# A change to a kernel

A Trainium2 kernel in raw Bass. Each change is traced through the code before it is run; then its result is given, and at the end why.

## The inputs

The reference program's inputs, by name, type and shape:

~~~text
x: float32 [128, 128, 512]
adj: float32 [128, 128]
L0_gnn_Wq: float32 [512, 512]
L0_gnn_bq: float32 [512]
L0_gnn_Wk: float32 [512, 512]
L0_gnn_bk: float32 [512]
L0_gnn_Wv: float32 [512, 512]
L0_gnn_bv: float32 [512]
L0_gnn_Wo: float32 [512, 512]
L0_gnn_bo: float32 [512]
L1_gnn_Wq: float32 [512, 512]
L1_gnn_bq: float32 [512]
L1_gnn_Wk: float32 [512, 512]
L1_gnn_bk: float32 [512]
L1_gnn_Wv: float32 [512, 512]
L1_gnn_bv: float32 [512]
~~~

## The kernel

This version passes the check below. Parts that the changes do not touch are left out, as marked.

~~~python
from contextlib import ExitStack
import concourse.bass as bass
from concourse import mybir
F32 = mybir.dt.float32
F32R = mybir.dt.float32r
ALU = mybir.AluOpType
ACT = mybir.ActivationFunctionType
P = 128
NODES = 128
D = 512
H = 8
HD = D // H
HB = 4
HALVES = H // HB
NC = D // P
GB = 2
T = GB * NODES
SCALE = 1.0 / 8.0
EPS = 1e-5
SQ = 32
BLK = P // SQ
MASKED = -1000000000.0
BIG = 3.0e38
WEIGHTS = ["q0", "k0", "v0", "o0", "q1", "k1", "v1"]
N_STAGE = 6
DVE_W = 2
FIRST_W = 6
assert HD * 2 == P and NC * 2 == H and HB == NC
def adj_resnorm_kernel(nc, x_tok, x_feat, adj, wts, biases, out):
    G = x_feat.shape[0]
    def live(group):
        return not isinstance(group, int) or 0 <= group < G
    with ExitStack() as ctx:
        def sb(name, shape, dt=F32):
            return ctx.enter_context(nc.sbuf_tensor(name, shape, dt))
        def ps(name, shape):
            return ctx.enter_context(nc.psum_tensor(name, shape, F32))
        def sem(name):
            return ctx.enter_context(nc.semaphore(name))
# ... lines 40 to 50 left out
        x1_res = sb("x1_res", [P, GB, D])
        prob = [sb(f"prob{b}", [P, HALVES, HB, NODES]) for b in range(GB)]
        blocks_t = sb("blocks_t", [P, BLK, HALVES, HB, SQ])
        prob_t = [sb(f"prob_t{b}", [P, BLK, HALVES, HB, SQ]) for b in range(GB)]
# ... lines 55 to 58 left out
        x1_turned = [place.rearrange("p (n c t) -> p n c t", n=BLK, c=NC)
                     for place in (prob_t[1][:].rearrange("p n i h q -> p (n i h q)")[:, :D], y[:, 1, :])]
        xt_raw = y[:].rearrange("p b (c n) -> p (b c) n", n=T)
        at1 = [s[:].rearrange("p i h n -> p (i h n)")[:, :D] for s in prob]
        ident = sb("ident", [P, P])
        mask = [sb(f"mask{l}", [P, NODES]) for l in range(2)]
        bo_row = sb("bo_row", [P, D])
        bv1_row = sb("bv1_row", [P, D])
# ... lines 67 to 80 left out
        ps_proj = [ps(f"ps_proj{i}", [P, 512]) for i in range(2)]
        ps_score = [[ps(f"ps_score{b}{i}", [P, HB, NODES]) for i in range(HALVES)] for b in range(GB)]
        ps_att = ps("ps_att", [P, 512])
        ps_turn = ps("ps_turn", [P, NC, P])
        staged = [sem(f"staged{i}") for i in range(N_STAGE)]
        w_hi_set = sem("w_hi_set")
        w_lo_set = sem("w_lo_set")
        small_in = sem("small_in")
        consts_set = sem("consts_set")
        dve_passed = sem("dve_passed")
        sp_passed = sem("sp_passed")
        mask_step = sem("mask_step")
        ident_set = sem("ident_set")
        bv_split = sem("bv_split")
        bv_wo_done = sem("bv_wo_done")
        bo_set = sem("bo_set")
# ... lines 97 to 119 left out
        att_done = [sem(f"att_done{l}") for l in range(2)]
        at_hi_set = sem("at_hi_set")
        at_lo_set = sem("at_lo_set")
        wo_done = sem("wo_done")
        at1_set = sem("at1_set")
        back_done = sem("back_done")
        sum_set = [sem(f"sum_set{l}") for l in range(2)]
        stats_set = [sem(f"stats_set{l}") for l in range(2)]
        mean_set = [sem(f"mean_set{l}") for l in range(2)]
# ... lines 129 to 135 left out
        x1_res_set = sem("x1_res_set")
        def need(eng, semaphore, value):
            if not isinstance(value, int) or value > 0:
                eng.wait_ge(semaphore, value)
        def steps(eng, phase_a, phase_b, last_steps, between=None):
            for g in range(3):
                phase_a(g)
                if g == 0 and between:
                    between()
                phase_b(g)
            with eng.Fori(3, G) as g:
                phase_a(g)
                phase_b(g)
            last_steps()
        def emptied(g, u):
            def of_layer(l, group, i):
                if i < 4:
                    return (q_lo_set if i < 2 else k_raw_set)[l], group * 2 + i % 2 + 1
                return v_set[l], group * 2 + i - 3
# ... lines 155 to 159 left out
        def need_bank(eng, g, u):
            for back in range(2, 14, 2):
                s, n = (g, u - back) if u >= back else (g - 1, u - back + 14)
                if isinstance(s, int) and s < 0:
                    return
                last = emptied(s, n)
                if last:
                    eng.wait_ge(*last)
                    return
        def k_block(part, i, e):
            return part[e * HD:(e + 1) * HD, :, 2 * i:2 * i + 2, e, :]
        def k_source(e):
            return k_raw[e * HD:(e + 1) * HD].rearrange("p c (b n) -> p b c n", b=GB)
        def x0_half(part, half):
            return part[:, half * NC // 2:(half + 1) * NC // 2, :]
        def x1_part(part, b):
            return part[1][:, :, b * NODES:(b + 1) * NODES].rearrange("p c (n t) -> p c n t", n=BLK)
        block = ctx.enter_context(nc.Block())
        @block.sync
        def _(sp):
# ... lines 180 to 191 left out
            def phase_a(g):
                if live(g - 1):
                    carry_x1(g - 1, 0)
                if live(g - 2):
                    carry_blocks(1, g - 2, 0)
                if live(g - 1):
                    carry_x1(g - 1, 1)
                if live(g) and not (isinstance(g, int) and g == 0):
                    need(sp, ln_set[0], g * 2)
                    sp.dma_start(x_res[:], x_tok[g]).then_inc(x_in, 16)
                if live(g - 2):
                    carry_blocks(1, g - 2, 1)
                    store(g - 2, 0)
            def carry_blocks(l, group, b):
                if l == 0 and live(group - 2):
                    sp.wait_ge(att_done[1], (group - 2) * 2 + b + 1)
                elif l == 1 and live(group + 1):
                    sp.wait_ge(att_done[0], (group + 1) * 2 + b + 1)
                else:
                    need(sp, att_done[l], group * 2 + b - 1)
                sp.sem_inc(sp_passed, 1)
                m = group + 1 if l == 1 else group - 1
                if b == 1 and live(m) and (l == 1 or not live(group - 2)):
                    sp.wait_ge(x1_hi_set, m * 2 + 1)
                    sp.sem_inc(sp_passed, 1)
                    sp.wait_ge(x1_lo_set, m * 2 + 1)
                    sp.sem_inc(sp_passed, 1)
                sp.wait_ge(blocks_set[l], group * 4 + 2 * b + 2)
                for n in range(BLK):
                    sp.dma_start(prob_t[b][:, n].rearrange("p e c q -> p (e c q)"),
                                 blocks_t[n * SQ:(n + 1) * SQ].rearrange("p n e c q -> p n (e c q)")
                                 ).then_inc(probt_in[l], 16)
            def carry_x1(m, b):
                if b == 0:
                    sp.wait_ge(att_done[0], m * 2 + 2)
                    sp.sem_inc(sp_passed, 1)
                sp.wait_ge(x1_blocks_set, m * 2 + b + 1)
                for n in range(BLK):
                    sp.dma_start(x1_turned[b][:, n].rearrange("p c t -> p (c t)"),
                                 x1_blocks[b][n * SQ:(n + 1) * SQ].rearrange("p (n k) -> p n k", n=BLK)
                                 ).then_inc(x1t_in[b], 16)
            def load_raw(g, half):
                need(sp, x0_hi_set, g * 2)
                need(sp, x0_lo_set, g * 2)
                sp.sem_inc(sp_passed, 1)
                if live(g - 2):
                    sp.wait_ge(x1_hi_set, (g - 1) * 2)
                    sp.sem_inc(sp_passed, 1)
                    sp.wait_ge(x1_lo_set, (g - 1) * 2)
                    sp.sem_inc(sp_passed, 1)
                if live(g - 3):
                    sp.wait_ge(y_out[half], (g - 2) * 16)
                    sp.sem_inc(sp_passed, 1)
                sp.dma_start(x0_half(xt_raw, half), x0_half(x_feat[g], half)).then_inc(raw_in[half], 16)
            def store(j, b):
                sp.wait_ge(ln_set[1], j * 2 + b + 1)
                sp.dma_start(out[j, b], y[:, b, :]).then_inc(y_out[b], 16)
            def phase_b(g):
                y_unused = not live(g - 2)
                if y_unused and live(g + 1):
                    load_raw(g + 1, 0)
                    load_raw(g + 1, 1)
                if live(g):
                    carry_blocks(0, g, 0)
                if not y_unused and live(g + 1):
                    load_raw(g + 1, 0)
                if live(g):
                    carry_blocks(0, g, 1)
                if live(g - 2):
                    store(g - 2, 1)
                if not y_unused and live(g + 1):
                    load_raw(g + 1, 1)
            def last_steps():
                carry_x1(G - 1, 0)
                carry_x1(G - 1, 1)
                carry_blocks(1, G - 2, 0)
                carry_blocks(1, G - 2, 1)
                store(G - 2, 0)
                carry_blocks(1, G - 1, 0)
                store(G - 2, 1)
                carry_blocks(1, G - 1, 1)
                store(G - 1, 0)
                store(G - 1, 1)
            for g in range(3):
                phase_a(g)
# ... lines 277 to 286 left out
        def _(pe):
            def project_t(l, ps_out, w, chunks, done):
                for i, m in enumerate(chunks):
                    cols = slice(m * P, m * P + P)
                    for c in range(NC):
                        parts = [(w_hi[w], xt_hi[l]), (w_hi[w], xt_lo[l]), (w_lo[w], xt_hi[l])]
                        for n, (wp, xp) in enumerate(parts):
                            last = pe.matmul(ps_out[:, i * T:(i + 1) * T], wp[:, c, cols], xp[:, c, :],
                                             start=(c == 0 and n == 0), stop=(c == NC - 1 and n == 2))
                last.then_inc(done, 1)
            def project(ps_out, hi, lo, w, done):
                for c in range(NC):
                    parts = [(hi(c), w_hi[w]), (hi(c), w_lo[w]), (lo(c), w_hi[w])]
                    for n, (xp, wp) in enumerate(parts):
                        last = pe.matmul(ps_out[:, :], xp, wp[:, c, :],
                                         start=(c == 0 and n == 0), stop=(c == NC - 1 and n == 2))
                last.then_inc(done, 1)
            def unit(l, g, u, group, i):
                need_bank(pe, g, u)
                bank = ps_proj[u % 2]
                if i < 4:
                    project_t(l, bank, ("q" if i < 2 else "k") + str(l), (2 * (i % 2), 2 * (i % 2) + 1), qk_done[l])
                else:
                    tok = slice((i - 4) * NODES, (i - 3) * NODES)
                    project(bank, lambda c: xt_hi[l][:, c, tok], lambda c: xt_lo[l][:, c, tok], f"v{l}", v_done[l])
            def scores(l, group, b, banks_free, count):
                pe.wait_ge(q_lo_set[l], group * 2 + 2)
                pe.wait_ge(k_lo_even_set[l], group * 2 + 2)
                pe.wait_ge(k_lo_odd_set[l], group * 2 + 2)
                tok = slice(b * NODES, (b + 1) * NODES)
                for i in range(HALVES):
                    need(pe, banks_free, count + 2 * b + i + 1)
                    for c in (2 * i, 2 * i + 1):
                        ps_pair = ps_score[b][i][:, 2 * (c % 2):2 * (c % 2) + 2, :]
                        parts = [(q_hi, k_hi), (q_hi, k_lo), (q_lo, k_hi)]
                        for n, (qp, kp) in enumerate(parts):
                            last = pe.matmul(ps_pair, qp[:, c, tok], kp[:, b, c], start=(n == 0), stop=(n == 2))
                    last.then_inc(score_done[l], 1)
            def attend(l, group, b):
                pe.wait_ge(probt_in[l], (group * 2 + b + 1) * 16 * BLK)
                pe.wait_ge(v_set[l], group * 2 + b + 1)
                for c in range(NC):
                    for e in range(2):
                        h = 2 * c + e
                        last = pe.matmul(ps_att[e * HD:(e + 1) * HD, c * NODES:(c + 1) * NODES],
                                         v[l][b][:, h * HD:(h + 1) * HD], prob_t[b][:, :, h // HB, h % HB, :],
                                         start=True, stop=True)
                last.then_inc(att_done[l], 1)
            def wo(group, b):
                pe.wait_ge(at_hi_set, group * 2 + b + 1)
                pe.wait_ge(at_lo_set, group * 2 + b + 1)
                need_bank(pe, group, 12 + b)
                project(ps_proj[b], lambda c: at_hi[:, c, :], lambda c: at_lo[:, c, :], "o0", wo_done)
            def transpose_back(j, b):
                pe.wait_ge(at1_set, j * 2 + b + 1)
                need(pe, sum_set[1], j * 2 + b)
                for c in range(NC):
                    last = pe.transpose(ps_turn[:, c, :], at1[b][:, c * NODES:(c + 1) * NODES], ident[:])
                last.then_inc(back_done, 1)
            def phase_a(g):
                j, m = g - 2, g - 1
                att, proj = live(j), live(g)
                def layer0_unit(i):
                    if proj:
                        if i == 0:
                            pe.wait_ge(x0_hi_set, g * 2 + 2)
                            pe.wait_ge(x0_lo_set, g * 2 + 2)
                        if isinstance(g, int) and g == 0 and i % 2 == 0:
                            pe.wait_ge(w_hi_set, i + 2)
                            pe.wait_ge(w_lo_set, i + 2)
                        unit(0, g, i, g, i)
                if att:
                    free = (masked_set[0], m * 4) if live(m) else (masked_set[1], j * 4 - 4)
                    scores(1, j, 0, *free)
                    scores(1, j, 1, *free)
                if live(m):
                    wo(m, 1)
                layer0_unit(0)
                layer0_unit(1)
                layer0_unit(2)
                layer0_unit(3)
                if att:
                    if live(m):
                        need(pe, at_hi_set, g * 2)
                        need(pe, at_lo_set, g * 2)
                    else:
                        need(pe, at1_set, j * 2)
                    attend(1, j, 0)
                layer0_unit(4)
                if att:
                    transpose_back(j, 0)
                layer0_unit(5)
                if att:
                    pe.wait_ge(at1_set, j * 2 + 1)
                    attend(1, j, 1)
            def phase_b(g):
                j, m = g - 2, g - 1
                att, proj = live(g), live(m)
                def layer1_unit(i):
                    if proj:
                        if i == 0:
                            pe.wait_ge(x1_hi_set, m * 2 + 2)
                            pe.wait_ge(x1_lo_set, m * 2 + 2)
                        if isinstance(g, int) and g == 1 and i == 0:
                            pe.wait_ge(w_hi_set, 2 * len(WEIGHTS))
                            pe.wait_ge(w_lo_set, 2 * len(WEIGHTS))
                        unit(1, g, 6 + i, m, i)
                if att:
                    free = (masked_set[1], j * 4) if live(j) else (masked_set[0], g * 4 - 4)
                    scores(0, g, 0, *free)
                if live(j):
                    transpose_back(j, 1)
                if att:
                    scores(0, g, 1, *free)
                layer1_unit(0)
                layer1_unit(1)
                layer1_unit(2)
                layer1_unit(3)
                layer1_unit(4)
                if att:
                    if isinstance(g, int) and g == 0:
                        pe.wait_ge(bo_set, 1)
                    if live(j):
                        pe.wait_ge(at1_set, j * 2 + 2)
                    else:
                        need(pe, at_hi_set, g * 2)
                        need(pe, at_lo_set, g * 2)
                    attend(0, g, 0)
                layer1_unit(5)
                if att:
                    wo(g, 0)
                    attend(0, g, 1)
            def last_steps():
                j, m = G - 2, G - 1
                def layer1_unit(i):
                    unit(1, G, 6 + i, m, i)
# ... lines 423 to 431 left out
                pe.wait_ge(at_lo_set, G * 2)
                attend(1, j, 0)
                layer1_unit(3)
                transpose_back(j, 0)
                attend(1, j, 1)
                layer1_unit(4)
                transpose_back(j, 1)
                scores(1, m, 0, masked_set[1], m * 4 - 4)
                scores(1, m, 1, masked_set[1], m * 4 - 4)
                layer1_unit(5)
                for b in range(GB):
                    pe.wait_ge(at1_set, m * 2 + b)
                    attend(1, m, b)
                    transpose_back(m, b)
            def bias_product():
                pe.wait_ge(ident_set, 2)
                pe.wait_ge(bv_split, 2)
                pe.wait_ge(w_hi_set, FIRST_W + 2)
                pe.wait_ge(w_lo_set, FIRST_W + 2)
                project(ps_att, lambda c: at_hi[:, c, :], lambda c: at_lo[:, c, :], "o0", bv_wo_done)
            steps(pe, phase_a, phase_b, last_steps, bias_product)
        @block.scalar
        def _(act):
# ... lines 455 to 463 left out
            def weight_high(i):
                n, half = halves[i]
                act.wait_ge(staged[i % N_STAGE], 16 * (i // N_STAGE + 1))
                act.wait_ge(w_hi_set, i)
                act.activation(w_hi[n][:, 2 * half:2 * half + 2, :].rearrange("p c n -> p (c n)"),
                               stage[i % N_STAGE], ACT.Copy).then_inc(w_hi_set, 1)
            for i in range(DVE_W, FIRST_W):
                weight_high(i)
            act.wait_ge(small_in, 16 * 9)
            def zero_k():
                act.wait_ge(zeros_set, 1)
                for part in (k_hi, k_lo):
                    for b in range(GB):
                        act.activation(part[:, b].rearrange("p c e n -> p (c e n)"), x1[:].rearrange("p b n -> p (b n)"),
                                       ACT.Copy).then_inc(zeros_set, 1)
            def qk_out(l, u, group, i, taken_by, times, split_by, halves_split):
                act.wait_ge(qk_done[l], group * 4 + i + 1)
# ... lines 481 to 485 left out
                for n in range(2):
# ... lines 487 to 494 left out
                    last = act.activation(dst, src, ACT.Identity, bias=bias[:, m:m + 1])
                last.then_inc((q_hi_set if i < 2 else k_raw_set)[l], 1)
            def v_out(l, u, group, b, used_by, times):
                act.wait_ge(v_done[l], group * 2 + b + 1)
                need(act, att_done[used_by], times)
                act.activation(v[l][b][:], ps_proj[u % 2][:, :], ACT.Copy).then_inc(v_set[l], 1)
            def exps(l, group, b, i):
                act.wait_ge(masked_set[l], group * 4 + 2 * b + i + 1)
                for n in range(HB):
                    last = act.activation(prob[b][:, i, n, :], prob[b][:, i, n, :], ACT.Exp,
                                          bias=neg_max[l][b][:, i, n:n + 1], scale=-1.0,
                                          accum_out=row_sum[l][b][:, i, n:n + 1])
                last.then_inc(exp_set[l], 1)
            def x1_high(m, b):
                act.wait_ge(x1t_in[b], (m + 1) * 16 * BLK)
                need(act, qk_done[1], m * 4)
                need(act, v_done[1], m * 2)
                act.activation(x1_part(xt_hi, b), x1_turned[b].rearrange("p n c t -> p c n t"), ACT.Copy
                               ).then_inc(x1_hi_set, 1)
            def at1_copy(j, b):
                act.wait_ge(att_done[1], j * 2 + b + 1)
                act.wait_ge(blocks_set[1], j * 4 + 2 * b + 2)
                act.activation(at1[b], ps_att[:], ACT.Copy).then_inc(at1_set, 1)
            def phase_a(g):
                j, m = g - 2, g - 1
                att, proj, xt = live(j), live(g), live(m)
                def q_or_k(i):
                    if proj:
                        l, last = (1, j) if att else (0, g - 1)
                        qk_out(0, i, g, i, l, last * 4 + 4,
                               *((0, g * 2 + 1) if i == 3 else (l, last * 2 + 2)))
                def at1_out(b):
                    if att:
                        at1_copy(j, b)
                def more_weights(i):
                    if isinstance(g, int) and g == 0:
                        weight_high(FIRST_W + 2 * i)
                        weight_high(FIRST_W + 2 * i + 1)
                if att:
                    exps(1, j, 0, 0)
                    exps(1, j, 0, 1)
                if att:
                    exps(1, j, 1, 0)
                q_or_k(0)
                if isinstance(g, int) and g == 0:
                    zero_k()
                if att:
                    exps(1, j, 1, 1)
                q_or_k(1)
                if xt:
                    x1_high(m, 0)
                more_weights(0)
                q_or_k(2)
                more_weights(1)
                q_or_k(3)
                more_weights(2)
                more_weights(3)
                at1_out(0)
                if xt:
                    x1_high(m, 1)
                if proj:
                    v_out(0, 4, g, 0, *((1, j * 2 + 1) if att else (0, g * 2 - 1)))
                    v_out(0, 5, g, 1, 0, g * 2)
            def phase_b(g):
                j, m = g - 2, g - 1
                att, proj = live(g), live(m)
                def q_or_k(i):
                    if proj:
                        l, last = (0, g) if att else (1, m - 1)
                        qk_out(1, 6 + i, m, i, l, last * 4 + 4,
                               *((1, m * 2 + 1) if i == 3 else (l, last * 2 + 2)))
                def at_high(b):
                    if att:
                        act.wait_ge(att_done[0], g * 2 + b + 1)
                        need(act, wo_done, g * 2 + b)
                        act.activation(at_hi[:].rearrange("p c n -> p (c n)"), ps_att[:], ACT.Copy
                                       ).then_inc(at_hi_set, 1)
                if live(j):
                    at1_copy(j, 1)
                if att:
                    exps(0, g, 0, 0)
                    exps(0, g, 0, 1)
                q_or_k(0)
                if att:
                    exps(0, g, 1, 0)
                q_or_k(1)
                if att:
                    exps(0, g, 1, 1)
                q_or_k(2)
                q_or_k(3)
                at_high(0)
                if proj:
                    v_out(1, 10, m, 0, *((0, g * 2 + 1) if att else (1, m * 2 - 1)))
                    v_out(1, 11, m, 1, 1, m * 2)
                at_high(1)
# ... lines 590 to 613 left out
        def _(dve):
# ... lines 615 to 624 left out
            def x0_high(group, half):
                need(dve, qk_done[0], group * 4)
                need(dve, v_done[0], group * 2)
                dve.wait_ge(raw_in[half], (group + 1) * 16)
                dve.tensor_copy(x0_half(xt_hi[0], half), x0_half(xt_raw, half)).then_inc(x0_hi_set, 1)
# ... lines 630 to 634 left out
            def constants():
                dve.tensor_scalar(mask[0][:], mask[0][:], -1.0, 1.0, ALU.mult, ALU.add).then_inc(mask_step, 1)
                dve.wait_ge(mask_step, 1)
                dve.tensor_scalar(mask[0][:], mask[0][:], MASKED / SCALE, None, ALU.mult).then_inc(mask_step, 1)
                dve.tensor_scalar(mask[1][:], mask[1][:], 0.0, MASKED / SCALE, ALU.is_equal, ALU.mult).then_inc(mask_step, 1)
                dve.wait_ge(mask_step, 3)
                dve.tensor_copy(at_hi[:], bv0_col[:].unsqueeze(2).to_broadcast([P, NC, NODES])).then_inc(bv_split, 1)
                dve.wait_ge(bv_split, 1)
                dve.tensor_tensor(at_lo[:], bv0_col[:].unsqueeze(2).to_broadcast([P, NC, NODES]),
                                  at_hi[:].bitcast(F32), ALU.subtract).then_inc(bv_split, 1)
                dve.wait_ge(zeros_set, 1 + 2 * GB)
            def mask_scores(l, group, b, halves=range(HALVES)):
                if 0 in halves:
                    if l == 0 and live(group - 2):
                        need(dve, back_done, (group - 2) * 2 + b + 1)
                    elif l == 1 and live(group + 1):
                        need(dve, blocks_set[0], (group + 1) * 4 + 2 * b + 2)
                    else:
                        need(dve, blocks_set[l], group * 4 + 2 * b - 2)
                        if l == 1:
                            need(dve, back_done, group * 2 + b - 1)
                for i in halves:
                    dve.wait_ge(score_done[l], group * 4 + 2 * b + i + 1)
                    dve.sem_inc(dve_passed, 1)
                    for n in range(HB):
                        last = dve.tensor_tensor_reduce(prob[b][:, i, n, :], ps_score[b][i][:, n, :], mask[l][:],
                                                        -SCALE, BIG, ALU.add, ALU.min,
                                                        neg_max[l][b][:, i, n:n + 1])
                    last.then_inc(masked_set[l], 1)
            def invert_sums(l, group, b):
                for i in range(HALVES):
                    dve.wait_ge(exp_set[l], group * 4 + 2 * b + i + 1)
                    dve.reciprocal(inv_sum[l][b][:, i, :], row_sum[l][b][:, i, :]).then_inc(inv_set[l], 1)
            def q_low(l, u, group, i):
                dve.wait_ge(q_hi_set[l], group * 2 + i + 1)
                for n in range(2):
                    m = 2 * i + n
                    last = dve.scalar_tensor_tensor(q_lo[:, m, :], ps_proj[u % 2][:, n * T:(n + 1) * T],
                                                    bq_col[l][:, m:m + 1], q_hi[:, m, :].bitcast(F32),
                                                    ALU.add, ALU.subtract)
                last.then_inc(q_lo_set[l], 1)
            def k_split(l, group, i):
                dve.wait_ge(k_raw_set[l], group * 2 + i + 1)
                for e in range(2):
                    hi, raw = k_block(k_hi, i, e), k_source(e)
                    dve.tensor_copy(hi, raw).then_inc(k_hi_set[l], 1)
                dve.wait_ge(k_hi_set[l], group * 4 + 2 * i + 2)
                dve.tensor_tensor(k_block(k_lo, i, 1), raw, hi.bitcast(F32), ALU.subtract).then_inc(k_lo_odd_set[l], 1)
            def statistics(l, group, b):
                done = group * 2 + b + 1
                row = (x_res if l == 0 else y)[:, b, :]
                dve.wait_ge(sum_set[l], done)
                dve.bn_stats(stats[l][:, b, :], row).then_inc(stats_set[l], 1)
                dve.wait_ge(stats_set[l], done)
                dve.sem_inc(dve_passed, 1)
                dve.bn_aggr(mean_var[l][:, b, :], stats[l][:, b, :]).then_inc(mean_set[l], 1)
                dve.wait_ge(mean_set[l], done)
                dve.tensor_scalar(var_eps[l][:, b:b + 1], mean_var[l][:, b, 1:2], EPS, None, ALU.add
                                  ).then_inc(eps_set[l], 1)
            def normalise(l, group, b):
                done = group * 2 + b + 1
                dve.wait_ge(rstd_set[l], done)
                if l == 0:
                    need(dve, x1_blocks_set, done - 2)
                    need(dve, x1_res_set, done - 2)
                src, dst = (x_res, x1) if l == 0 else (y, y)
                dve.tensor_scalar(dst[:, b, :], src[:, b, :], mean_var[l][:, b, 0:1], rstd[l][:, b:b + 1],
                                  ALU.subtract, ALU.mult).then_inc(ln_set[l], 1)
            def transpose_blocks(l, group, b, carried, times):
                need(dve, carried, times)
                if l == 1 and b == 0 and live(group + 1):
                    dve.wait_ge(x1t_in[0], (group + 2) * 16 * BLK)
                for i in range(HALVES):
                    dve.wait_ge(norm_set[l], group * 4 + 2 * b + i + 1)
                    dve.transpose(blocks_t[:, :, i].rearrange("p n h q -> p h n q"),
                                  prob[b][:, i].rearrange("p h (n k) -> p h n k", k=SQ)).then_inc(blocks_set[l], 1)
            def transpose_x1(m, b):
                if b == 0:
                    dve.wait_ge(probt_in[0], (m + 1) * 2 * 16 * BLK)
                else:
                    dve.wait_ge(x0_lo_set, m * 2 + 4 if live(m + 1) else G * 2)
# ... lines 716 to 720 left out
            def x1_low(m, b):
                dve.wait_ge(x1_hi_set, m * 2 + b + 1)
                dve.tensor_tensor(x1_part(xt_lo, b), x1_turned[b].rearrange("p n c t -> p c n t"),
                                  x1_part(xt_hi, b).bitcast(F32), ALU.subtract).then_inc(x1_lo_set, 1)
            def residual1(j, b):
                dve.wait_ge(back_done, j * 2 + b + 1)
                dve.wait_ge(x0_lo_set, j * 2 + 6 if live(j + 2) else G * 2)
                dve.wait_ge(x1t_in[1], (j + 2 if live(j + 1) else G) * 16 * BLK)
                dve.wait_ge(x1_lo_set, j * 2 + 4 if live(j + 1) else G * 2)
                if not isinstance(j, int) or j > 0:
                    dve.wait_ge(y_out[b], j * 16)
                dve.wait_ge(x1_res_set, j * 2 + b + 1)
                dve.tensor_tensor(y[:, b, :], ps_turn[:].rearrange("p c n -> p (c n)"), x1_res[:, b, :], ALU.add).then_inc(sum_set[1], 1)
            def at_low(g, b):
                dve.wait_ge(at_hi_set, g * 2 + b + 1)
                dve.tensor_tensor(at_lo[:].rearrange("p c n -> p (c n)"), ps_att[:],
                                  at_hi[:].rearrange("p c n -> p (c n)").bitcast(F32), ALU.subtract
                                  ).then_inc(at_lo_set, 1)
            def residual0(g, b):
                dve.wait_ge(wo_done, g * 2 + b + 1)
                dve.wait_ge(x_res_set, g + 1)
                dve.tensor_tensor(x_res[:, b, :], ps_proj[b][:, :], x_res[:, b, :], ALU.add).then_inc(sum_set[0], 1)
            def phase_a(g):
                j, m = g - 2, g - 1
                per = 2 * 16 * BLK
                def more_weights(i):
                    if isinstance(g, int) and g == 0:
                        weight_low(FIRST_W + 2 * i)
                        weight_low(FIRST_W + 2 * i + 1)
                if live(j):
                    mask_scores(1, j, 0, (0,))
                if live(m) and live(g):
                    x0_high(g, 1)
                if live(j):
                    mask_scores(1, j, 0, (1,))
                if live(m):
                    normalise(0, m, 0)
                    transpose_x1(m, 0)
                if live(j):
                    mask_scores(1, j, 1, (0,))
                    invert_sums(1, j, 0)
                    mask_scores(1, j, 1, (1,))
                if live(m):
                    residual0(m, 1)
                    statistics(0, m, 1)
                if live(g):
                    q_low(0, 0, g, 0)
                if live(j):
                    transpose_blocks(1, j, 0, *((probt_in[0], g * per) if live(m) else (probt_in[1], j * per)))
                if isinstance(g, int) and g == 0:
                    constants()
                if live(m):
                    normalise(0, m, 1)
                if live(g):
                    q_low(0, 1, g, 1)
                if live(m):
                    transpose_x1(m, 1)
                    x1_low(m, 0)
                more_weights(0)
                if live(j):
                    invert_sums(1, j, 1)
                if live(g):
                    k_split(0, g, 0)
                more_weights(1)
                if live(j):
                    transpose_blocks(1, j, 1, probt_in[1], j * per + per // 2)
                if live(g):
                    k_split(0, g, 1)
                more_weights(2)
                more_weights(3)
                if live(m):
                    x1_low(m, 1)
                if live(j):
                    residual1(j, 0)
                    statistics(1, j, 0)
                    normalise(1, j, 0)
            def phase_b(g):
                j, m = g - 2, g - 1
                per = 2 * 16 * BLK
                att = live(g)
                if att:
                    mask_scores(0, g, 0)
                    mask_scores(0, g, 1)
                    invert_sums(0, g, 0)
                if live(m):
                    q_low(1, 6, m, 0)
                if att:
                    transpose_blocks(0, g, 0, *((probt_in[1], j * per + per) if live(j) else (probt_in[0], g * per)))
                if live(m):
                    q_low(1, 7, m, 1)
                if att:
                    invert_sums(0, g, 1)
                if live(m):
                    k_split(1, m, 0)
                if att:
                    transpose_blocks(0, g, 1, probt_in[0], g * per + per // 2)
                if live(j):
                    residual1(j, 1)
                    statistics(1, j, 1)
                if att:
                    at_low(g, 0)
                if live(j):
                    normalise(1, j, 1)
                if live(m):
                    k_split(1, m, 1)
                if not isinstance(g, int) or g + 1 < G:
                    x0_high(g + 1, 0)
                if att:
                    residual0(g, 0)
                    statistics(0, g, 0)
                    at_low(g, 1)
            def last_steps():
# ... lines 833 to 848 left out
                q_low(1, 7, m, 1)
                transpose_blocks(1, j, 1, probt_in[1], j * per + per // 2)
                k_split(1, m, 0)
                k_split(1, m, 1)
                residual1(j, 0)
                statistics(1, j, 0)
                normalise(1, j, 0)
                mask_scores(1, m, 0)
                mask_scores(1, m, 1)
                residual1(j, 1)
                statistics(1, j, 1)
                invert_sums(1, m, 0)
                normalise(1, j, 1)
                transpose_blocks(1, m, 0, probt_in[1], m * per)
                invert_sums(1, m, 1)
                transpose_blocks(1, m, 1, probt_in[1], m * per + per // 2)
                for b in range(GB):
                    residual1(m, b)
                    statistics(1, m, b)
                    normalise(1, m, b)
            def add_bias_product():
                dve.wait_ge(w_lo_set, 2 * len(WEIGHTS))
                dve.wait_ge(bv_wo_done, 1)
                dve.tensor_tensor(bo_row[:], ps_att[:], bo_row[:], ALU.add).then_inc(bo_set, 1)
            for g in range(3):
                phase_a(g)
# ... lines 875 to 883 left out
        @block.gpsimd
        def _(pool):
            pool.memset(x1[:], 0.0).then_inc(zeros_set, 1)
            pool.memset(ident[:], 0.0).then_inc(ident_set, 1)
            pool.wait_ge(ident_set, 1)
            pool.affine_select(out=ident[:], in_=ident[:], compare_op=ALU.not_equal, fill=1.0, base=0,
                               pattern=[[-1, P]], channel_multiplier=1).then_inc(ident_set, 1)
            def x0_low(group, half):
                pool.wait_ge(x0_hi_set, group * 2 + half + 1)
                pool.tensor_tensor(x0_half(xt_lo[0], half), x0_half(xt_raw, half), x0_half(xt_hi[0], half).bitcast(F32),
                                   ALU.subtract).then_inc(x0_lo_set, 1)
            def inverse_deviation(l, group, b):
                done = group * 2 + b + 1
                pool.wait_ge(eps_set[l], done)
                need(pool, ln_set[l], done - 2)
                pool.tensor_tensor(rstd[l][:, b:b + 1], var_eps[l][:, b:b + 1], minus_half[:], ALU.pow
                                   ).then_inc(rstd_set[l], 1)
            def normalise_probs(l, group, b):
                for i in range(HALVES):
                    pool.wait_ge(inv_set[l], group * 4 + 2 * b + i + 1)
                    pool.tensor_tensor(prob[b][:, i], prob[b][:, i],
                                       inv_sum[l][b][:, i, :].unsqueeze(2).to_broadcast([P, HB, NODES]), ALU.mult
                                       ).then_inc(norm_set[l], 1)
            def k_low_even(l, group, i):
                pool.wait_ge(k_hi_set[l], group * 4 + 2 * i + 1)
                pool.tensor_tensor(k_block(k_lo, i, 0), k_source(0), k_block(k_hi, i, 0).bitcast(F32), ALU.subtract
                                   ).then_inc(k_lo_even_set[l], 1)
            def copy_x1(m, b):
                pool.wait_ge(ln_set[0], m * 2 + b + 1)
                need(pool, sum_set[1], m * 2 + b - 1)
                pool.tensor_tensor(x1_res[:, b, :], x1[:, b, :], bv1_row[:], ALU.add).then_inc(x1_res_set, 1)
            def phase_a(g):
                j, m = g - 2, g - 1
                if live(m) and live(g):
                    x0_low(g, 1)
                if live(j):
                    normalise_probs(1, j, 0)
                if live(m):
                    inverse_deviation(0, m, 1)
                if live(j):
                    normalise_probs(1, j, 1)
                if live(g):
                    k_low_even(0, g, 0)
                    k_low_even(0, g, 1)
                    pool.wait_ge(x_in, (g + 1) * 16)
                    if isinstance(g, int) and g == 0:
                        pool.wait_ge(bo_set, 1)
                    pool.tensor_tensor(x_res[:], x_res[:], bo_row[:].unsqueeze(1).to_broadcast([P, GB, D]), ALU.add
                                       ).then_inc(x_res_set, 1)
                if live(j):
                    inverse_deviation(1, j, 0)
            def phase_b(g):
                j, m = g - 2, g - 1
                if live(g):
                    normalise_probs(0, g, 0)
                    normalise_probs(0, g, 1)
                if live(m):
                    k_low_even(1, m, 0)
                if live(j):
                    inverse_deviation(1, j, 1)
                if live(m):
                    k_low_even(1, m, 1)
                    copy_x1(m, 0)
                    copy_x1(m, 1)
                if live(g):
                    if not isinstance(g, int) or g + 1 < G:
                        x0_low(g + 1, 0)
                    inverse_deviation(0, g, 0)
            def last_steps():
# ... lines 953 to 965 left out
                inverse_deviation(1, m, 1)
            pool.memset(minus_half[:], -0.5).then_inc(consts_set, 1)
            pool.wait_ge(consts_set, 1)
            x0_low(0, 0)
            x0_low(0, 1)
# ... lines 971 to 979 left out
def kernel(**inputs):
# ... lines 981 to 1003 left out
    aps = {n: nc.dram_tensor(n, a.shape, mybir.dt.from_np(a.dtype), kind="ExternalInput").ap()
           for n, a in arrays.items()}
    out = nc.dram_tensor("out", (groups, GB, NODES, D), F32, kind="ExternalOutput").ap()
# ... lines 1007 to 1011 left out
~~~

## The check

Each version is built for the chip and then run in the instruction-level simulator with its race detector on. The run must end, and the outputs must be finite and agree with the reference within bounds. A version can fail by a data race, a semaphore race, a deadlock, NaN or inf, wrong values, a read of memory that it has not written, or a refusal by the build. The simulator fills memory that was never written with NaN and refuses most reads of bytes that still belong to an earlier tile. The race detector takes semaphore waits and drains, with what follows from them, as order. Queue order serves between TensorE's matmuls and transposes, except in the row-tile case below; on another engine it does not order a compute instruction's write after an earlier compute instruction's read, whatever the distance. It also counts as data races, when nothing orders them, two engines on one PSUM bank and 32-partition quadrant, reads included; two matmuls from different row tiles of one tiling mode into one bank and quadrant; and two Pool instructions in which different Q7 cores both read or both write the same 16 partitions, the cores being counted from each operand's start partition. A wait on an engine's compute instruction covers its earlier compute instructions. Most reads of SBUF or PSUM bytes last written under another tensor's name are refused, padding included.

## Change 1, to the kernel above

~~~diff
--- before.py
+++ after.py
@@ -59,8 +59,11 @@
         x1_turned = [place.rearrange("p (n c t) -> p n c t", n=BLK, c=NC)
                      for place in (prob_t[1][:].rearrange("p n i h q -> p (n i h q)")[:, :D], y[:, 1, :])]
         xt_raw = y[:].rearrange("p b (c n) -> p (b c) n", n=T)
-        at1 = [s[:].rearrange("p i h n -> p (i h n)")[:, :D] for s in prob]
-        ident = sb("ident", [P, P])
+        prob_flat = [s[:].rearrange("p i h n -> p (i h n)") for s in prob]
+        at1 = [s[:, :D].rearrange("p (c n q) -> p c n q", n=BLK, q=SQ) for s in prob_flat]
+        at1_blocks = [s[:, D:] for s in prob_flat]
+        at1_turned = [s[:].rearrange("p n i h q -> p (n i h q)")[:, :D].rearrange("p (r c f) -> p r c f", r=BLK, c=NC)
+                      for s in prob_t]
         mask = [sb(f"mask{l}", [P, NODES]) for l in range(2)]
         bo_row = sb("bo_row", [P, D])
         bv1_row = sb("bv1_row", [P, D])
@@ -81,7 +84,6 @@
         ps_proj = [ps(f"ps_proj{i}", [P, 512]) for i in range(2)]
         ps_score = [[ps(f"ps_score{b}{i}", [P, HB, NODES]) for i in range(HALVES)] for b in range(GB)]
         ps_att = ps("ps_att", [P, 512])
-        ps_turn = ps("ps_turn", [P, NC, P])
         staged = [sem(f"staged{i}") for i in range(N_STAGE)]
         w_hi_set = sem("w_hi_set")
         w_lo_set = sem("w_lo_set")
@@ -90,7 +92,6 @@
         dve_passed = sem("dve_passed")
         sp_passed = sem("sp_passed")
         mask_step = sem("mask_step")
-        ident_set = sem("ident_set")
         bv_split = sem("bv_split")
         bv_wo_done = sem("bv_wo_done")
         bo_set = sem("bo_set")
@@ -122,7 +123,8 @@
         at_lo_set = sem("at_lo_set")
         wo_done = sem("wo_done")
         at1_set = sem("at1_set")
-        back_done = sem("back_done")
+        at1_blocks_set = sem("at1_blocks_set")
+        at1_in = [sem(f"at1_in{b}") for b in range(GB)]
         sum_set = [sem(f"sum_set{l}") for l in range(2)]
         stats_set = [sem(f"stats_set{l}") for l in range(2)]
         mean_set = [sem(f"mean_set{l}") for l in range(2)]
@@ -201,7 +203,7 @@
                     sp.dma_start(x_res[:], x_tok[g]).then_inc(x_in, 16)
                 if live(g - 2):
                     carry_blocks(1, g - 2, 1)
-                    store(g - 2, 0)
+                    carry_at1(g - 2, 0)
             def carry_blocks(l, group, b):
                 if l == 0 and live(group - 2):
                     sp.wait_ge(att_done[1], (group - 2) * 2 + b + 1)
@@ -209,6 +211,11 @@
                     sp.wait_ge(att_done[0], (group + 1) * 2 + b + 1)
                 else:
                     need(sp, att_done[l], group * 2 + b - 1)
+                if l == 0 and live(group - 2):
+                    sp.sem_inc(sp_passed, 1)
+                    sp.wait_ge(sum_set[1], (group - 2) * 2 + b + 1)
+                elif l == 1 and not live(group + 1):
+                    need(sp, sum_set[1], group * 2 + b - 1)
                 sp.sem_inc(sp_passed, 1)
                 m = group + 1 if l == 1 else group - 1
                 if b == 1 and live(m) and (l == 1 or not live(group - 2)):
@@ -221,6 +228,14 @@
                     sp.dma_start(prob_t[b][:, n].rearrange("p e c q -> p (e c q)"),
                                  blocks_t[n * SQ:(n + 1) * SQ].rearrange("p n e c q -> p n (e c q)")
                                  ).then_inc(probt_in[l], 16)
+            def carry_at1(j, b):
+                sp.wait_ge(att_done[1], j * 2 + b + 1)
+                sp.sem_inc(sp_passed, 1)
+                sp.wait_ge(at1_blocks_set, j * 2 + b + 1)
+                for n in range(BLK):
+                    sp.dma_start(at1_turned[b][:, n].rearrange("p c f -> p (c f)"),
+                                 at1_blocks[b][n * SQ:(n + 1) * SQ].rearrange("p (n k) -> p n k", n=BLK)
+                                 ).then_inc(at1_in[b], 16)
             def carry_x1(m, b):
                 if b == 0:
                     sp.wait_ge(att_done[0], m * 2 + 2)
@@ -251,8 +266,12 @@
                 if y_unused and live(g + 1):
                     load_raw(g + 1, 0)
                     load_raw(g + 1, 1)
+                if live(g - 2):
+                    carry_at1(g - 2, 1)
                 if live(g):
                     carry_blocks(0, g, 0)
+                if live(g - 2):
+                    store(g - 2, 0)
                 if not y_unused and live(g + 1):
                     load_raw(g + 1, 0)
                 if live(g):
@@ -266,10 +285,14 @@
                 carry_x1(G - 1, 1)
                 carry_blocks(1, G - 2, 0)
                 carry_blocks(1, G - 2, 1)
+                carry_at1(G - 2, 0)
+                carry_at1(G - 2, 1)
                 store(G - 2, 0)
                 carry_blocks(1, G - 1, 0)
                 store(G - 2, 1)
                 carry_blocks(1, G - 1, 1)
+                carry_at1(G - 1, 0)
+                carry_at1(G - 1, 1)
                 store(G - 1, 0)
                 store(G - 1, 1)
             for g in range(3):
@@ -337,12 +360,6 @@
                 pe.wait_ge(at_lo_set, group * 2 + b + 1)
                 need_bank(pe, group, 12 + b)
                 project(ps_proj[b], lambda c: at_hi[:, c, :], lambda c: at_lo[:, c, :], "o0", wo_done)
-            def transpose_back(j, b):
-                pe.wait_ge(at1_set, j * 2 + b + 1)
-                need(pe, sum_set[1], j * 2 + b)
-                for c in range(NC):
-                    last = pe.transpose(ps_turn[:, c, :], at1[b][:, c * NODES:(c + 1) * NODES], ident[:])
-                last.then_inc(back_done, 1)
             def phase_a(g):
                 j, m = g - 2, g - 1
                 att, proj = live(j), live(g)
@@ -373,8 +390,6 @@
                         need(pe, at1_set, j * 2)
                     attend(1, j, 0)
                 layer0_unit(4)
-                if att:
-                    transpose_back(j, 0)
                 layer0_unit(5)
                 if att:
                     pe.wait_ge(at1_set, j * 2 + 1)
@@ -394,9 +409,6 @@
                 if att:
                     free = (masked_set[1], j * 4) if live(j) else (masked_set[0], g * 4 - 4)
                     scores(0, g, 0, *free)
-                if live(j):
-                    transpose_back(j, 1)
-                if att:
                     scores(0, g, 1, *free)
                 layer1_unit(0)
                 layer1_unit(1)
@@ -432,19 +444,15 @@
                 pe.wait_ge(at_lo_set, G * 2)
                 attend(1, j, 0)
                 layer1_unit(3)
-                transpose_back(j, 0)
                 attend(1, j, 1)
                 layer1_unit(4)
-                transpose_back(j, 1)
                 scores(1, m, 0, masked_set[1], m * 4 - 4)
                 scores(1, m, 1, masked_set[1], m * 4 - 4)
                 layer1_unit(5)
                 for b in range(GB):
                     pe.wait_ge(at1_set, m * 2 + b)
                     attend(1, m, b)
-                    transpose_back(m, b)
             def bias_product():
-                pe.wait_ge(ident_set, 2)
                 pe.wait_ge(bv_split, 2)
                 pe.wait_ge(w_hi_set, FIRST_W + 2)
                 pe.wait_ge(w_lo_set, FIRST_W + 2)
@@ -514,7 +522,8 @@
             def at1_copy(j, b):
                 act.wait_ge(att_done[1], j * 2 + b + 1)
                 act.wait_ge(blocks_set[1], j * 4 + 2 * b + 2)
-                act.activation(at1[b], ps_att[:], ACT.Copy).then_inc(at1_set, 1)
+                act.activation(at1[b], ps_att[:].rearrange("p (c q n) -> p c n q", c=NC, n=BLK), ACT.Copy
+                               ).then_inc(at1_set, 1)
             def phase_a(g):
                 j, m = g - 2, g - 1
                 att, proj, xt = live(j), live(g), live(m)
@@ -646,13 +655,13 @@
             def mask_scores(l, group, b, halves=range(HALVES)):
                 if 0 in halves:
                     if l == 0 and live(group - 2):
-                        need(dve, back_done, (group - 2) * 2 + b + 1)
+                        need(dve, at1_in[b], (group - 1) * 16 * BLK)
                     elif l == 1 and live(group + 1):
                         need(dve, blocks_set[0], (group + 1) * 4 + 2 * b + 2)
                     else:
                         need(dve, blocks_set[l], group * 4 + 2 * b - 2)
                         if l == 1:
-                            need(dve, back_done, group * 2 + b - 1)
+                            need(dve, at1_in[b], group * 16 * BLK)
                 for i in halves:
                     dve.wait_ge(score_done[l], group * 4 + 2 * b + i + 1)
                     dve.sem_inc(dve_passed, 1)
@@ -722,15 +731,20 @@
                 dve.wait_ge(x1_hi_set, m * 2 + b + 1)
                 dve.tensor_tensor(x1_part(xt_lo, b), x1_turned[b].rearrange("p n c t -> p c n t"),
                                   x1_part(xt_hi, b).bitcast(F32), ALU.subtract).then_inc(x1_lo_set, 1)
+            def transpose_at1(j, b):
+                dve.wait_ge(at1_set, j * 2 + b + 1)
+                dve.transpose(at1_blocks[b].rearrange("p (n c f) -> p c n f", n=BLK, c=NC), at1[b]
+                              ).then_inc(at1_blocks_set, 1)
             def residual1(j, b):
-                dve.wait_ge(back_done, j * 2 + b + 1)
+                dve.wait_ge(at1_in[b], (j + 1) * 16 * BLK)
                 dve.wait_ge(x0_lo_set, j * 2 + 6 if live(j + 2) else G * 2)
                 dve.wait_ge(x1t_in[1], (j + 2 if live(j + 1) else G) * 16 * BLK)
                 dve.wait_ge(x1_lo_set, j * 2 + 4 if live(j + 1) else G * 2)
                 if not isinstance(j, int) or j > 0:
                     dve.wait_ge(y_out[b], j * 16)
                 dve.wait_ge(x1_res_set, j * 2 + b + 1)
-                dve.tensor_tensor(y[:, b, :], ps_turn[:].rearrange("p c n -> p (c n)"), x1_res[:, b, :], ALU.add).then_inc(sum_set[1], 1)
+                total, other = (t[:, b, :].rearrange("p (c r f) -> p r c f", c=NC, r=BLK) for t in (y, x1_res))
+                dve.tensor_tensor(total, at1_turned[b], other, ALU.add).then_inc(sum_set[1], 1)
             def at_low(g, b):
                 dve.wait_ge(at_hi_set, g * 2 + b + 1)
                 dve.tensor_tensor(at_lo[:].rearrange("p c n -> p (c n)"), ps_att[:],
@@ -791,23 +805,31 @@
                 if live(m):
                     x1_low(m, 1)
                 if live(j):
-                    residual1(j, 0)
-                    statistics(1, j, 0)
-                    normalise(1, j, 0)
+                    transpose_at1(j, 0)
             def phase_b(g):
                 j, m = g - 2, g - 1
                 per = 2 * 16 * BLK
                 att = live(g)
+                if live(j):
+                    transpose_at1(j, 1)
                 if att:
                     mask_scores(0, g, 0)
-                    mask_scores(0, g, 1)
+                if live(j):
+                    residual1(j, 0)
+                    statistics(1, j, 0)
+                if att:
                     invert_sums(0, g, 0)
                 if live(m):
                     q_low(1, 6, m, 0)
                 if att:
+                    mask_scores(0, g, 1, (0,))
                     transpose_blocks(0, g, 0, *((probt_in[1], j * per + per) if live(j) else (probt_in[0], g * per)))
                 if live(m):
                     q_low(1, 7, m, 1)
+                if att:
+                    mask_scores(0, g, 1, (1,))
+                if live(j):
+                    normalise(1, j, 0)
                 if att:
                     invert_sums(0, g, 1)
                 if live(m):
@@ -849,19 +871,23 @@
                 q_low(1, 7, m, 1)
                 transpose_blocks(1, j, 1, probt_in[1], j * per + per // 2)
                 k_split(1, m, 0)
+                transpose_at1(j, 0)
                 k_split(1, m, 1)
+                transpose_at1(j, 1)
                 residual1(j, 0)
                 statistics(1, j, 0)
                 normalise(1, j, 0)
                 mask_scores(1, m, 0)
-                mask_scores(1, m, 1)
                 residual1(j, 1)
                 statistics(1, j, 1)
+                mask_scores(1, m, 1)
                 invert_sums(1, m, 0)
                 normalise(1, j, 1)
                 transpose_blocks(1, m, 0, probt_in[1], m * per)
                 invert_sums(1, m, 1)
                 transpose_blocks(1, m, 1, probt_in[1], m * per + per // 2)
+                transpose_at1(m, 0)
+                transpose_at1(m, 1)
                 for b in range(GB):
                     residual1(m, b)
                     statistics(1, m, b)
@@ -884,10 +910,6 @@
         @block.gpsimd
         def _(pool):
             pool.memset(x1[:], 0.0).then_inc(zeros_set, 1)
-            pool.memset(ident[:], 0.0).then_inc(ident_set, 1)
-            pool.wait_ge(ident_set, 1)
-            pool.affine_select(out=ident[:], in_=ident[:], compare_op=ALU.not_equal, fill=1.0, base=0,
-                               pattern=[[-1, P]], channel_multiplier=1).then_inc(ident_set, 1)
             def x0_low(group, half):
                 pool.wait_ge(x0_hi_set, group * 2 + half + 1)
                 pool.tensor_tensor(x0_half(xt_lo[0], half), x0_half(xt_raw, half), x0_half(xt_hi[0], half).bitcast(F32),
@@ -930,12 +952,13 @@
                         pool.wait_ge(bo_set, 1)
                     pool.tensor_tensor(x_res[:], x_res[:], bo_row[:].unsqueeze(1).to_broadcast([P, GB, D]), ALU.add
                                        ).then_inc(x_res_set, 1)
-                if live(j):
-                    inverse_deviation(1, j, 0)
             def phase_b(g):
                 j, m = g - 2, g - 1
                 if live(g):
                     normalise_probs(0, g, 0)
+                if live(j):
+                    inverse_deviation(1, j, 0)
+                if live(g):
                     normalise_probs(0, g, 1)
                 if live(m):
                     k_low_even(1, m, 0)
~~~

### Trace

**Step 1, the hunks in order.**
- Views: `at1` becomes [P, c, n, q] over the first 512 columns of `prob[b]`, `at1_blocks` takes the last 512, and `at1_turned` is [P, r, c, f] over the first 512 columns of `prob_t[b]`. `ident` goes.
- `ps_turn`, `ident_set` and `back_done` go. `at1_blocks_set` and `at1_in[0..1]` come.
- SP: `carry_at1` is new, `carry_blocks` gains `sum_set[1]` waits, and `store(j, 0)` moves to phase_b.
- PE: all `transpose_back` calls go, with the `ident_set` wait.
- ACT: `at1_copy` writes in a permuted order.
- DVE: `mask_scores` waits on `at1_in`. `transpose_at1` is new, `residual1` reads `at1_turned`, and `residual1`, `statistics` and `normalise` for (1, j, 0) move to phase_b. `last_steps` is reordered.
- Pool: the ident set-up goes, and `inverse_deviation(1, j, 0)` moves to phase_b.

**Step 2, do the indices compose to a transpose?** `ps_att` column c*128 + q*4 + n holds token t = 4q+n, with feature c*128+p. ACT puts it at `at1[p, c, n, q]`. The DVE transpose works on 32×32 blocks, as the Trainium skill states on its VectorE page. With p = 32r+f, the value lands at partition 32r+q, column (n, c, f). The DMA for block r reads partitions 32r..32r+31 as [32, 4, 128] into [128, 128], so destination partition 4q+n = t, column (r, c, f). `residual1` views `y` and `x1_res` as `"p (c r f) -> p r c f"`, i.e. feature c*128+32r+f. That is the right feature and token.

**Step 3, operand legality.** The ACT read of PSUM is fp32 with three free dims, and its output is contiguous. The DVE transpose has the same four-dim shape as `transpose_blocks`. Does the DMA step partitions in a later dim? The source is [32, 4, 128] with dim 0 the partition, and the destination keeps all 128 partitions in dim 0, so neither written pattern does. `residual1` has two SBUF inputs, both starting at partition 0, so the quadrant hazard is absent. Semaphores rise by one net; SBUF and PSUM shrink.

**Step 4, who owns `prob[b]`?** `at1_copy` waits `blocks_set[1] >= j*4+2b+2`, so both halves of `prob[b]` have been transposed out. `transpose_at1` overwrites columns 512.., last read by DVE itself in `transpose_blocks`. DVE queue order would not cover that write after read, but `at1_set` does, because ACT waited on `blocks_set` first. The next writer is `mask_scores(0, g, b)`: `at1_in[b] >= (g-1)*64`. For g=2 this is 64, four DMAs of 16 from `carry_at1(0, b)`; for g=3 it is 128. Those DMAs waited `at1_blocks_set`, so the read of `at1` is finished too. For layer 1, group G-1, the wait is (G-1)*64, which is group G-2's carry. Closed.

**Step 5, who owns `prob_t[b]`?** `carry_at1` waits `att_done[1] >= 2j+b+1`, so `attend(1, j, b)` has read it. The next write is `carry_blocks(0, g, b)`, which now waits `sum_set[1] >= 2(g-2)+b+1`, exactly `residual1(j, b)`. In the tail, `carry_blocks(1, G-1, b)` waits 2(G-1)+b-1 = 2(G-2)+b+1, again the right count. For l=1 with a live next group, `attend(0, group+1, b)` lies between, behind that layer-0 carry. `x1_turned[0]` shares `prob_t[1]`: `carry_x1(m, 0)` waits for the last layer-0 attend, and `carry_blocks(1, j, 1)` waits `x1_hi_set` and `x1_lo_set` at 2m+1 before `carry_at1(j, 1)` is reached. Ordered.

**Step 6, `y` after the move.** `residual1(j, 0)` in phase_b keeps its waits: x0_lo at 2g+2, `x1t_in[1]` at (j+2)*64, x1_lo at 2j+4, `y_out[0]` at 16j. `store(j, 0)` now precedes `load_raw(g+1, 0)` in SP, and that load waits `y_out[0] >= (g-1)*16`, j+1 stores. In the tail, does the later `store(G-3, 0)` clash with a write of `y` by `transpose_x1`? Its remaining lines and `x1_blocks` are left out. A bare issue-order reliance would not have ordered it in the passing code either; a `y_out` wait reports that DMA finished, and such a count is indifferent to the move. `mean_var[1]` is rewritten only after `y_out`, which follows `ln_set[1]`.

**Step 7, deadlock in a middle trip.** DVE phase_a ends at `transpose_at1(j, 0)`, needing ACT's `at1_out(0)`, needing `attend(1, j, 0)`, needing SP's `carry_blocks(1, j, 0)`, which is earlier than `carry_at1(j, 0)`. In phase_b DVE starts with `transpose_at1(j, 1)`; ACT's first item is `at1_copy(j, 1)`, fed by PE's last item of phase_a. SP then does `carry_at1(j, 1)`, and waits sum 2j+1: `residual1(j, 0)` needs only `mask_scores(0, g, 0)` before it, whose scores PE issues first.

Next, `q_low(1, 6)` precedes the first mask half of b=1. ACT's `q_or_k(0)` precedes `exps(0, g, 1, 0)`, and it can proceed, since PE's scores for b=1 wait on layer-1 masks of phase_a only. `q_low(1, 7)` needs `q_or_k(1)`, after that exps, whose mask is already done. The second half follows and feeds `exps(0, g, 1, 1)`.

Pool: `normalise_probs(0, g, 0)`, then `inverse_deviation(1, j, 0)`, whose eps DVE produced before `invert_sums(0, g, 0)`. DVE's `normalise(1, j, 0)` then gets its rstd. SP's `store(j, 0)` is released before `transpose_blocks(0, g, 1)` and its `carry_blocks(0, g, 1)`; the latter waits sum 2j+2, from `residual1(j, 1)`, which needs no later SP work. No cycle.

**Step 8, first trips and tail.** For g=0 and 1 no `carry_at1` runs and `carry_blocks(0, 0..1)` takes neither new branch, so nothing waits for a missing increment. In `last_steps`, SP carries at1 of G-2 for both b before `store(G-2, 0)`. DVE transposes both before `residual1(j, 0)`. `transpose_at1(j, 0)` sits between the two `k_split`s: PE's `attend(1, j, 0)` and unit 3 need nothing from DVE after `k_split(1, m, 0)`. ACT's and Pool's tail orders are partly left out. In the old order, scores of m followed `at1_copy(j, 1)` through `transpose_back`, so that copy cannot sit behind m's exps. For m, `transpose_at1(m, 0..1)` waits on `attend(1, m, b)`, fed by SP's two carries; PE's b=1 attend waits `at1_set >= 2m+1`, from ACT alone.

**Step 9, waits lost with the removed blocks.** `ps_att` reuse: `attend(1, j, 1)` keeps `at1_set` 2j+1, `attend(0, g, 0)` keeps 2j+2, and the tail keeps 2m+b. `ident` has no printed reader left. `copy_x1` still waits sum 2m+b-1, i.e. `residual1(m-1, b)`, which phase_b performs without needing that copy. `neg_max` and `row_sum` reuse stays behind `blocks_set` and `at1_in`.

**Step 10, can a semaphore wait be met by the wrong increments?** `at1_in[b]` counts four DMAs per group and is waited only at full multiples of 64. The next group's DMAs follow `at1_blocks_set`, which DVE raises after passing the earlier wait. `sum_set[1]` has one producer in order. Clean.

**Step 11, weighing.** No fault was found. The riskiest new access is the carry of layer 0's blocks into `prob_t[b]` while `at1_turned` is still read; `sp.wait_ge(sum_set[1], (group - 2) * 2 + b + 1)` closes it. What remains is the unseen tail order, where a deadlock or race would be the likeliest surprise. The forecast is that the version passes.

Verdict before the run: it passes the check (chance of passing: 83 in 100).

### Result

The version failed with a data race.

~~~text
PsumBankConflict: PSUM bank conflict (core 0): PE WRITE(ps_att) and the earlier Activation READ(ps_att) both use PSUM bank 6, partitions 0-31, and nothing orders them: the earlier instruction is Activation instruction #3714 and engine PE is only synchronized with Activation instructions through #3711.
Prior Instruction I-2714 : ACT Activation wait:S[blocks_set1]>=250 out=[dt.float32@prob0_set:[[1024, 128], [1, 512]]] in=[dt.float32@ps_att_set:[[512, 128], [128, 4], [1, 4], [4, 32]], 0, 1, 0] func=ActivationFunctionType.Copy  update:S[at1_set]++1
Current Instruction I-2129 :  PE Matmult wait:S[v_set1]>=126 out=[dt.float32@ps_att_set:[[512, 64], [1, 128]]] in=[dt.float32@prob_t1_set:[[1024, 128], [256, 4], [1, 32]], dt.float32@v_second1_set:[[512, 128], [1, 64]]] start_tensor_calc=True stop_tensor_calc=True tile_size=(128, 64) tile_position=(0, 0) 
~~~

## Trying a fix

The PE matmul waits `v_set[1] >= 126`, which is group*2+b+1 for `attend(1, 62, 1)`. The Activation read waits `blocks_set[1] >= 250`, which is j*4+2b+2 for `at1_copy(62, 0)`. Both use the one bank of `ps_att`. The middle trips and `phase_a` still wait `at1_set >= 2j+1` before `attend(1, j, 1)`, so the unguarded place is `last_steps`, with j = G-2. There the order between the two attends came from `transpose_back(j, 0)`, whose first line waited for exactly that count. The change deleted the call and left `attend(1, j, 1)` behind unit 3 alone. PE needs `at1_set >= 2j+1` again, immediately before that attend. A wait on DVE or SP would be later than necessary. The other printed attends keep their guards; those of group m wait 2m+b.

~~~diff
--- before.py
+++ after.py
@@ -445,4 +445,5 @@
                 attend(1, j, 0)
                 layer1_unit(3)
+                pe.wait_ge(at1_set, j * 2 + 1)
                 attend(1, j, 1)
                 layer1_unit(4)
~~~

The increment to 2j+1 rides on `at1_copy(j, 0)` itself, so PE cannot write `ps_att` before that read ends. The passing version waited for the same count at the same place, so a new cycle on ACT's partly hidden tail is unlikely. For m, `at1_set >= 2m` covers `at1_copy(j, 1)`. What remains is a second fault in the tail of DVE, ACT or Pool that this one hid; it weighs moderately. Chance of passing: 86 in 100.

The patched version passed the check.

The run confirms that the one restored wait removes the conflict and that no second fault lay behind it in this check; the patched version was not run on a chip. The wait cures the fault: it names the copy that reads `ps_att`. It adds no more order than the passing kernel had, and gives up only an overlap of that copy with `attend(1, j, 1)`, which was never safe.

## Why change 1 failed

The deciding rule comes from the check: accesses by two engines to one PSUM bank and quadrant need an order. Before the change, a wait inside a neighbouring PE call supplied it, and PE's queue order passed it on to the next attend.

A run on a chip could go wrong: the Trainium skill's PSUM page says such an overlap raises `PSUM_COLLISION` and that colliding reads mostly return wrong data, and the matmuls with `start=True` could also replace columns not yet copied. How often the two would overlap in time was not measured.

The trace in hindsight. Step 9 went wrong. It set out to list the waits lost with the removed blocks and wrote "`attend(1, j, 1)` keeps `at1_set` 2j+1", then "the tail keeps 2m+b". The first is true only in `phase_a`, where `pe.wait_ge(at1_set, j * 2 + 1)` is printed. The second covers only the final loop, for group m. The tail's `attend(1, j, 1)` belongs to neither.

Inside `attend` only `probt_in` and `v_set` are waited for, and neither reports the copy out of `ps_att`.

Step 8 did see that in the old tail `scores` of m followed `at1_copy(j, 1)` through `transpose_back`, but used it only to argue about deadlock and ACT's order. It did not ask what the same helper's b=0 call had been ordering on PE. Its finding of no deadlock in the tail holds in the patched version's run.

To carry over. When a deleted block contains a semaphore wait, check at each place it was called, the tail included, whether every later access on that engine that relied on the wait is still ordered after the access it reported. For PSUM, check this for each bank and quadrant that another engine reads or writes.
